# A change to a kernel

A Trainium2 kernel in Tile for eight cores. Each change is traced through the code before it is run; then its result is given, and at the end why.

## The inputs

From the reference program:

~~~python
kernel_name = 'mk_decoder_postln_d1_seqx_r2_c735e5'
~~~

The reference program's inputs, by name, type and shape, before any split over the cores:

~~~text
x: bfloat16 [16, 224, 512]
ctx_1024: bfloat16 [16, 750, 512]
L0_attn_Wq: bfloat16 [32, 32]
L0_attn_Wk: bfloat16 [32, 32]
L0_attn_Wv: bfloat16 [32, 32]
L0_attn_Wu: bfloat16 [512, 512]
L0_attn_bu: bfloat16 [512]
L0_xattn_Wq: bfloat16 [512, 512]
L0_xattn_bq: bfloat16 [512]
L0_xattn_Wk: bfloat16 [512, 512]
L0_xattn_bk: bfloat16 [512]
L0_xattn_Wv: bfloat16 [512, 512]
L0_xattn_bv: bfloat16 [512]
L0_ffn_wf: bfloat16 [512, 512]
L0_ffn_uf: bfloat16 [512, 512]
L0_ffn_bf: bfloat16 [512]
L0_ffn_wi: bfloat16 [512, 512]
L0_ffn_ui: bfloat16 [512, 512]
L0_ffn_bi: bfloat16 [512]
L0_ffn_wc: bfloat16 [512, 512]
L0_ffn_uc: bfloat16 [512, 512]
L0_ffn_bc: bfloat16 [512]
L0_ffn_wo: bfloat16 [512, 512]
L0_ffn_uo: bfloat16 [512, 512]
L0_ffn_bo: bfloat16 [512]
L0_ffn_in_c: bfloat16 [512]
~~~

## The kernel

This version passes the check below.

~~~python
from contextlib import ExitStack
import concourse.bass as bass
import concourse.tile as tile
from concourse import mybir
from concourse.kernels.custom_comms.mesh import tile_mesh_alltoall_device
from concourse.libnrt import PhysicalAddress, get_dma_mask_from_physical, logical_to_physical_core_id
F32 = mybir.dt.float32
BF = mybir.dt.bfloat16
AF = mybir.ActivationFunctionType
ALU = mybir.AluOpType
AX = mybir.AxisListType
GROUPS = [list(range(8))]
NEG = -1.0e30
D = 512
B = 224
HB = 112
T2 = 750
NB = 28
NENG = 8
def to_rank0(arm):
    dst = logical_to_physical_core_id(arm.logical - arm.logical % 8, arm.node_id_4)
    mask = get_dma_mask_from_physical(arm.pa.phys, dst)
    eng = [e for e in range(16) if mask >> e & 1][:NENG]
    assert len(eng) == NENG
    pa = PhysicalAddress.from_phys(dst)
    return pa.pnc, pa.rid, sum(1 << e for e in eng)
def input_shard_spec():
    return {}
def kernel(tc, ins, outs):
    nc = tc.nc
    out = outs[0]
    pid = nc.partition_id()
    pe, dve, act, pool = nc.tensor, nc.vector, nc.scalar, nc.gpsimd
    with (
        tc.sbuf_pool(name="consts", bufs=1) as cp,
        tc.sbuf_pool(name="work", bufs=2) as wp,
        tc.psum_pool(name="ps_s", bufs=2) as ps_s,
        tc.psum_pool(name="ps_m", bufs=2) as ps_m,
        tc.psum_pool(name="ps_z", bufs=1) as ps_z,
    ):
        early = ExitStack()
        ep = early.enter_context(tc.sbuf_pool(name="early", bufs=1))
        x = ins["x"]
        ctx = ins["ctx_1024"]
        dma = nc.sync
        def sb(shape, name, dt=BF, **kw):
            return cp.tile(shape, dt, name=name, **kw)
        xT = [sb([128, 4, 240], f"xT{p}") for p in range(2)]
        xn = [sb([128, 2, D], f"xn{p}") for p in range(2)]
        cT = [ep.tile([128, 4, 752], BF, name=f"cT{p}") for p in range(2)]
        cn = [ep.tile([128, 6, D], BF, name=f"cn{p}") for p in range(2)]
        def load_x(p):
            row = pid + 8 * p
            dma.dma_start_transpose(
                out=xT[p][:, :, 0:B], in_=x[bass.ds(row, 1), :, :].rearrange("o b d -> (o b) d")
            )
            dma.dma_start(
                out=xn[p][0:HB], in_=x[bass.ds(row, 1), :, :].rearrange("o (h p) d -> (o p) h d", p=HB)
            )
            for h in range(2):
                dma.dma_start(out=xn[p][HB:HB + 1, h, :], in_=ins["L0_attn_bu"][:].unsqueeze(0))
        def load_ctx_t(p):
            src = ctx[bass.ds(pid + 8 * p, 1), :, :].rearrange("o b d -> (o b) d")
            dma.dma_start_transpose(out=cT[p][:, :, 0:736], in_=src[0:736, :])
            dma.dma_start_transpose(out=cT[p][:, :, 736:752], in_=src[734:750, :])
        def load_ctx_n(p):
            src = ctx[bass.ds(pid + 8 * p, 1), :, :].rearrange("o b d -> (o b) d")
            dma.dma_start(out=cn[p][:, 0:5, :], in_=src[0:640, :].rearrange("(k p) d -> p k d", p=128))
            dma.dma_start(out=cn[p][0:110, 5, :], in_=src[640:750, :])
        slot = {"L0_attn_Wu": "sA", "L0_ffn_wo": "sA", "L0_xattn_Wq": "sB", "L0_ffn_uo": "sB"}
        def load_wT(name):
            t = sb([128, 4, D], "T_" + name, tag=slot.get(name, "T_" + name))
            dma.dma_start_transpose(out=t[:], in_=ins[name][:, :])
            return t
        def load_w(name):
            t = sb([128, 4, D], "N_" + name, tag=slot.get(name, "N_" + name))
            dma.dma_start(out=t[:], in_=ins[name][:, :].rearrange("(k p) d -> p k d", p=128))
            return t
        def load_col(name):
            t = sb([128, 4], "C_" + name)
            with nc.allow_non_contiguous_dma(reason="small bias"):
                dma.dma_start(out=t[:], in_=ins[name][:].rearrange("(k p) -> p k", p=128))
            return t
        w3 = sb([32, 3, 32], "w3")
        load_x(0)
        for i, n in enumerate(("L0_attn_Wq", "L0_attn_Wk", "L0_attn_Wv")):
            nc.scalar.dma_start(out=w3[:, i, :], in_=ins[n][:, :])
        wuT = load_wT("L0_attn_Wu")
        wq = load_w("L0_xattn_Wq")
        wk = load_w("L0_xattn_Wk")
        bq = load_col("L0_xattn_bq")
        load_x(1)
        gb = [load_col("L0_ffn_b" + g) for g in "ifc"]
        inc = load_col("L0_ffn_in_c")
        load_ctx_t(0)
        x1s = [[sb([128, D], f"x1_{p}{i}") for i in range(2)] for p in range(2)]
        for p in range(2):
            for i in range(2):
                dma.dma_start(out=x1s[p][i][HB:HB + 1, :], in_=ins["L0_xattn_bv"][:].unsqueeze(0))
        load_ctx_n(0)
        wvT = load_wT("L0_xattn_Wv")
        gW = [load_wT("L0_ffn_w" + g) for g in "ifc"]
        gU = [load_wT("L0_ffn_u" + g) for g in "ifc"]
        load_ctx_n(1)
        bo = sb([1, D], "bo")
        dma.dma_start(out=bo[:], in_=ins["L0_ffn_bo"][:].unsqueeze(0))
        load_ctx_t(1)
        onesr = sb([1, 128], "onesr")
        dve.memset(onesr[:], 1.0)
        warm = sb([1, 8], "warm")
        act.activation(warm[:], onesr[:, 0:8], AF.Exp)
        ident = sb([128, 128], "ident")
        pool.memset(ident[:], 0.0)
        pool.affine_select(out=ident[:], in_=ident[:], pattern=[[-1, 128]], base=0, channel_multiplier=1,
                           compare_op=ALU.not_equal, fill=1.0)
        id4 = sb([32, 4, 32], "id4")
        dve.memset(id4[:], 0.0)
        dve.tensor_copy(id4[:], ident[0:32, 0:32].unsqueeze(1).to_broadcast([32, 4, 32]))
        maskS = sb([HB, 4, HB], "maskS")
        dve.memset(maskS[:], 0.0)
        pool.affine_select(out=maskS[:], in_=maskS[:], pattern=[[0, 4], [-1, HB]], base=0, channel_multiplier=1,
                           compare_op=ALU.is_ge, fill=NEG)
        oh = sb([128, 4, 128], "oh")
        dve.memset(oh[:], 0.0)
        for r in range(4):
            pool.affine_select(out=oh[32 * r:32 * r + 32], in_=oh[32 * r:32 * r + 32], pattern=[[-1, 4], [0, 128]],
                               base=0, channel_multiplier=1, compare_op=ALU.not_equal, fill=1.0)
        identb = sb([128, 128], "identb")
        pool.memset(identb[:], 0.0)
        pool.affine_select(out=identb[:], in_=identb[:], pattern=[[-1, 128]], base=0, channel_multiplier=1,
                           compare_op=ALU.not_equal, fill=1.0)
        pool.affine_select(out=identb[:, 0:HB], in_=identb[:, 0:HB], pattern=[[0, HB]], base=-HB, channel_multiplier=1,
                           compare_op=ALU.not_equal, fill=1.0)
        mhalf = sb([128, 2], "mhalf", F32)
        dve.memset(mhalf[:], -0.5)
        xo, qT, yT, PT0, PT1, q2T, UT, nm = [], [], [], [], [], [], [], []
        for p in range(2):
            xo.append(ep.tile([HB, 2, 16, 33], BF, name=f"xo{p}"))
            dve.memset(xo[p][:, :, :, 32:33], 1.0)
            dve.memset(xT[p][:, :, B:240], 0.0)
            qT.append(sb([128, 4, 240], f"qT{p}"))
            dve.memset(qT[p][:, :, B:240], 0.0)
            PT0.append(ep.tile([HB, 2, 16, 128], BF, name=f"PT0{p}"))
            dve.memset(PT0[p][:, :, :, HB:128], 0.0)
            PT1.append(sb([HB, 16, 128], f"PT1{p}"))
            dve.memset(PT1[p][:, :, HB:128], 0.0)
            nm.append(sb([HB, 2, 4, 32], f"nm{p}"))
            dve.memset(nm[p][:], 0.0)
            for lst, nme in ((yT, "yT"), (q2T, "q2T"), (UT, "UT")):
                ts = []
                for i in range(2):
                    t = sb([128, 4, 128], f"{nme}{p}{i}")
                    dve.memset(t[:, :, HB:128], 0.0)
                    ts.append(t)
                lst.append(ts)
        zi = [0]
        zfree = [True]
        def misc(name, dt=F32, n=512, z=False):
            if z and zfree[0]:
                zi[0] ^= 1
                return ps_z.tile([128, n], dt, name=name, tag=f"Z{zi[0]}")
            return ps_m.tile([128, n], dt, name=name, tag="misc")
        def stile(name):
            return ps_s.tile([128, 2, 512], F32, name=name, tag="S")
        wqr = sb([32, 4, 32], "wqr")
        dve.tensor_copy(wqr[:], w3[:, 0, :].unsqueeze(1).to_broadcast([32, 4, 32]))
        aq = sb([128, 128], "aq")
        wv4 = sb([128, 128], "wv4")
        dve.memset(aq[:], 0.0)
        dve.memset(wv4[:], 0.0)
        pt = misc("pa")
        pe.matmul(pt[:, 0:32], lhsT=wqr[:].rearrange("p r c -> p (r c)"), rhs=w3[:, 1, :], start=True, stop=True)
        for r in range(4):
            q = slice(32 * r, 32 * r + 32)
            (dve.tensor_scalar if r % 2 else lambda o, i, s, _, __: act.activation(o, i, AF.Copy, scale=s))(
                aq[q, q], pt[q, 0:32], float(D) ** -0.5, None, ALU.mult)
        pt = misc("pv")
        pe.matmul(pt[:, 0:32], lhsT=id4[:].rearrange("p r c -> p (r c)"), rhs=w3[:, 2, :], start=True, stop=True)
        for r in range(4):
            q = slice(32 * r, 32 * r + 32)
            dve.tensor_copy(wv4[q, q], pt[q, 0:32])
        wvu = sb([128, 4, D], "wvu")
        def fold_self():
            for g in range(4):
                pt = misc("pvu", z=True)
                pe.matmul(pt[:], lhsT=wv4[:], rhs=wuT[:, g, :], start=True, stop=True)
                act.copy(wvu[:, g, :], pt[:])
                yield
        wa = sb([128, 4, D], "wa")
        bqk = sb([128, 4], "bqk", F32)
        def fold_xattn():
            for dc in range(4):
                pt = misc("pwa", z=True)
                for k in range(4):
                    pe.matmul(pt[:], lhsT=wq[:, k, dc * 128:dc * 128 + 128], rhs=wk[:, k, :], start=(k == 0), stop=(k == 3))
                act.copy(wa[:, dc, :], pt[:])
                yield
            pt = misc("pbq", z=True)
            for dc in range(4):
                for k in range(4):
                    pe.matmul(pt[:, dc:dc + 1], lhsT=wk[:, k, dc * 128:dc * 128 + 128], rhs=bq[:, k:k + 1],
                              start=(k == 0), stop=(k == 3))
            dve.tensor_copy(bqk[:], pt[:, 0:4])
        gbs = sb([128, 3, 4], "gbs", F32)
        GS = (2.0, 2.0, 4.0)
        def prep_gates():
            for q in range(3):
                tc.keep_in_program_order(pool.tensor_scalar(gbs[:, q, :], gb[q][:], GS[q], None, ALU.mult))
            tc.keep_in_program_order(dve.tensor_scalar(gU[2][:], gU[2][:], 2.0, None, ALU.mult))
        last_pow = {}
        def layernorm(dst, src, tag):
            st = wp.tile([HB, 6], F32, name="st_" + tag)
            mv = wp.tile([HB, 2], F32, name="mv_" + tag)
            rs = wp.tile([HB, 1], F32, name="rs_" + tag)
            dve.bn_stats(st[:], src)
            dve.bn_aggr(mv[:], st[:])
            dve.tensor_scalar(rs[:], mv[:, 1:2], 1e-5, None, ALU.add)
            last_pow[tag] = pool.tensor_tensor(rs[:], rs[:], mhalf[0:HB, 0:1], ALU.pow)
            if tag == "a":
                dve.tensor_scalar(dst, src, mv[:, 0:1], rs[:], ALU.subtract, ALU.mult)
            else:
                nb = wp.tile([HB, 1], F32, name="nb_" + tag)
                dve.scalar_tensor_tensor(nb[:], mv[:, 0:1], -1.0, rs[:], ALU.mult, ALU.mult)
                act.activation(dst, src, AF.Identity, bias=nb[:], scale=rs[:])
        snd = [sb([128, 8, 4, NB], f"snd{p}", tag=f"snd{p}") for p in range(2)]
        rcv = [sb([128, 8, 4, NB], f"rcv{p}") for p in range(2)]
        def self_attention(p, z, side=iter(())):
            pool.tensor_copy(xo[p][:, :, :, 0:32], xn[p][0:HB].rearrange("p i (h c) -> p i h c", c=32))
            for gg in range(2):
                pt = misc("pq", z=z)
                for g2 in range(2):
                    pe.matmul(pt[:, g2 * B:(g2 + 1) * B], lhsT=aq[:], rhs=xT[p][:, gg * 2 + g2, 0:B], start=True, stop=True)
                act.copy(qT[p][:, gg * 2:gg * 2 + 2, 0:B], pt[:, 0:2 * B].rearrange("p (g b) -> p g b", g=2))
                yield
            nmp = wp.tile([HB, 2, 4, 4], F32, name="nmp")
            nmT = wp.tile([128, 2, HB], BF, name="nmT")
            def row_max(ib, jb, u):
                S = stile("S")
                diag = ib == jb
                if diag:
                    for r2 in range(2):
                        pe.matmul(S[:, r2, 0:448], lhsT=ident[0:HB, :], rhs=maskS[:].rearrange("p g j -> p (g j)"),
                                  start=True, stop=False, skip_group_check=True)
                for g in range(4):
                    for r2 in range(2):
                        q = slice(32 * (2 * u + r2), 32 * (2 * u + r2) + 32)
                        pe.matmul(S[:, r2, g * HB:(g + 1) * HB],
                                  lhsT=qT[p][q, g, ib * HB:ib * HB + 128],
                                  rhs=xT[p][q, g, jb * HB:(jb + 1) * HB],
                                  start=(not diag and g == 0), stop=True, skip_group_check=True)
                sv = S[0:HB, :, 0:448].rearrange("p r (g j) -> p r g j", g=4)
                dst = nm[p][:, 0, 2 * u:2 * u + 2, 0:4] if ib == 0 else nmp[:, jb, 2 * u:2 * u + 2, :]
                dve.tensor_reduce(dst, sv, axis=AX.X, op=ALU.max, negate=True)
            def max_T(ib):
                if ib:
                    dve.tensor_tensor(nm[p][:, 1, :, 0:4], nmp[:, 0], nmp[:, 1], ALU.min)
                ptb = misc("pnm", BF, 1024, z=z)
                pe.transpose(ptb[:, 0:HB], nm[p][:, ib].rearrange("p r g -> p (r g)"), ident[0:HB, 0:HB])
                dve.tensor_copy(nmT[:, ib, :], ptb[:, 0:HB])
            def exps(ib, jb, u):
                S = stile("S2")
                for g in range(4):
                    for r2 in range(2):
                        q = slice(32 * (2 * u + r2), 32 * (2 * u + r2) + 32)
                        pe.matmul(S[:, r2, g * HB:(g + 1) * HB],
                                  lhsT=xT[p][q, g, jb * HB:jb * HB + 128],
                                  rhs=qT[p][q, g, ib * HB:(ib + 1) * HB],
                                  start=(g == 0), stop=False, skip_group_check=True)
                    for r2 in range(2):
                        q = slice(32 * (2 * u + r2), 32 * (2 * u + r2) + 32)
                        pe.matmul(S[:, r2, g * HB:(g + 1) * HB], lhsT=oh[q, g, :], rhs=nmT[q, ib, :],
                                  start=False, stop=True, skip_group_check=True)
                sv = S[0:HB, :, 0:448].rearrange("p r (g j) -> p r g j", g=4)
                if jb == 0:
                    dst = PT0[p][:, ib, 8 * u:8 * u + 8, 0:HB]
                else:
                    dst = PT1[p][:, 8 * u:8 * u + 8, 0:HB]
                act.activation(dst.rearrange("p (r g) i -> p r g i", r=2), sv, AF.Exp)
                if ib == jb:
                    pool.affine_select(out=dst, in_=dst, pattern=[[0, 8], [1, HB]], base=0, channel_multiplier=-1,
                                       compare_op=ALU.is_ge, fill=0.0)
            def values(ib):
                Y = stile("Y")
                for r in range(4):
                    for g in range(4):
                        h, q = 4 * g + r, 4 * r + g
                        o = Y[:, h // 8, (h % 8) * 33:(h % 8) * 33 + 33]
                        first = r == 0 and g in (0, 2)
                        pe.matmul(o, lhsT=PT0[p][:, ib, q, :], rhs=xo[p][:, 0, h, :],
                                  start=first, stop=(ib == 0), skip_group_check=True)
                        if ib:
                            pe.matmul(o, lhsT=PT1[p][:, q, :], rhs=xo[p][:, 1, h, :],
                                      start=False, stop=True, skip_group_check=True)
                yv = Y[0:HB, :, 0:264].rearrange("p t (h c) -> p t h c", c=33)
                rec = wp.tile([HB, 2, 8], F32, name="rec")
                dve.reciprocal(rec[:], yv[:, :, :, 32])
                yn = wp.tile([HB, 2, 8, 32], BF, name="yn")
                dve.tensor_tensor(yn[:], yv[:, :, :, 0:32], rec[:].unsqueeze(3).to_broadcast([HB, 2, 8, 32]), ALU.mult)
                ptb = misc("pyt", BF, 1024, z=z)
                ynf = yn[:].rearrange("p t h c -> p (t h c)")
                for g in range(4):
                    pe.transpose(ptb[:, g * HB:(g + 1) * HB], ynf[:, g * 128:(g + 1) * 128], ident[0:HB, 0:HB])
                act.copy(yT[p][ib][:, :, 0:HB], ptb[:, 0:4 * HB].rearrange("p (g b) -> p g b", g=4))
            row_max(0, 0, 0)
            yield
            row_max(0, 0, 1)
            yield
            row_max(1, 1, 0)
            max_T(0)
            yield
            row_max(1, 1, 1)
            yield
            exps(0, 0, 0)
            yield
            row_max(1, 0, 0)
            yield
            exps(0, 0, 1)
            yield
            row_max(1, 0, 1)
            yield
            max_T(1)
            values(0)
            yield
            for jb in (1, 0):
                for u in range(2):
                    exps(1, jb, u)
                    yield
                    next(side, None)
                    yield
            values(1)
            yield
        def out_proj(p, ib, z):
            pt = misc("po", z=z)
            pe.matmul(pt[:], lhsT=identb[0:HB + 1, :], rhs=xn[p][0:HB + 1, ib, :], start=True, stop=False)
            for g in range(4):
                pe.matmul(pt[:], lhsT=yT[p][ib][:, g, :], rhs=wvu[:, g, :], start=False, stop=(g == 3))
            layernorm(x1s[p][ib][0:HB, :], pt[0:HB, :], "a")
        def cross_attention(p, ib, z=False):
            x1 = x1s[p][ib]
            x1T = wp.tile([128, 4, HB], BF, name="x1T")
            ptb = misc("pxt", BF, 1024, z=z)
            for k in range(4):
                pe.transpose(ptb[:, k * HB:(k + 1) * HB], x1[0:HB, k * 128:(k + 1) * 128], ident[0:HB, 0:HB])
            act.copy(x1T[:], ptb[:, 0:4 * HB].rearrange("p (k b) -> p k b", k=4))
            yield
            pt = misc("pq2", z=z)
            for dc in range(4):
                for k in range(4):
                    pe.matmul(pt[:, dc * HB:(dc + 1) * HB], lhsT=wa[:, k, dc * 128:(dc + 1) * 128], rhs=x1T[:, k, :],
                              start=(k == 0), stop=(k == 3))
            qt = q2T[p][ib]
            dve.tensor_tensor(qt[:, :, 0:HB], pt[:, 0:4 * HB].rearrange("p (k b) -> p k b", k=4),
                              bqk[:].unsqueeze(2).to_broadcast([128, 4, HB]), ALU.add)
            yield
            S = stile("Sx")
            for k in range(4):
                pe.matmul(S[:, 0, :], lhsT=qt[:, k, :], rhs=cT[p][:, k, 0:512], start=(k == 0), stop=(k == 3), skip_group_check=True)
                pe.matmul(S[:, 1, 0:224], lhsT=qt[:, k, :], rhs=cT[p][:, k, 512:736], start=(k == 0), stop=(k == 3), skip_group_check=True)
                pe.matmul(S[:, 1, 224:238], lhsT=qt[:, k, :], rhs=cT[p][:, k, 738:752], start=False, stop=(k == 3), skip_group_check=True)
            sv = S[0:HB].rearrange("p t j -> p (t j)")[:, 0:T2]
            nmx = wp.tile([HB, 1], F32, name="nmx")
            dve.tensor_reduce(nmx[:], sv, axis=AX.X, op=ALU.max, negate=True)
            P = wp.tile([HB, 768], BF, name="P")
            sm = wp.tile([HB, 1], F32, name="sm")
            act.activation(P[:, 0:T2], sv, AF.Exp, bias=nmx[:], accum_out=sm[:])
            rr = wp.tile([HB, 1], F32, name="rr")
            dve.reciprocal(rr[:], sm[:])
            dve.tensor_scalar(P[:, 0:T2], P[:, 0:T2], rr[:], None, ALU.mult)
            yield
            ptb = misc("pR", BF, 1024, z=z)
            for c in range(6):
                w = 128 if c < 5 else 110
                pe.transpose(ptb[0:w, c * HB:(c + 1) * HB], P[:, c * 128:c * 128 + w], ident[0:HB, 0:HB])
            PT2 = wp.tile([128, 6, HB], BF, name="PT2")
            dve.tensor_copy(PT2[:, 0:3, :], ptb[:, 0:3 * HB].rearrange("p (k b) -> p k b", k=3))
            act.copy(PT2[:, 3:5, :], ptb[:, 3 * HB:5 * HB].rearrange("p (k b) -> p k b", k=2))
            dve.tensor_copy(PT2[0:110, 5, :], ptb[0:110, 5 * HB:6 * HB])
            yield
            pt = misc("pu", z=z)
            for dc in range(4):
                for c in range(6):
                    w = 128 if c < 5 else 110
                    pe.matmul(pt[:, dc * HB:(dc + 1) * HB], lhsT=cn[p][0:w, c, dc * 128:(dc + 1) * 128], rhs=PT2[0:w, c, :],
                              start=(c == 0), stop=(c == 5))
            act.copy(UT[p][ib][:, :, 0:HB], pt[:, 0:4 * HB].rearrange("p (g b) -> p g b", g=4))
            yield
            pt = misc("pxo", z=z)
            pe.matmul(pt[:], lhsT=identb[0:HB + 1, :], rhs=x1[0:HB + 1, :], start=True, stop=False)
            for k in range(4):
                pe.matmul(pt[:], lhsT=UT[p][ib][:, k, :], rhs=wvT[:, k, :], start=False, stop=(k == 3))
            x2 = wp.tile([HB, D], BF, name="x2")
            layernorm(x2[:], pt[0:HB, :], "b")
            yield
            ptb = misc("px2", BF, 1024, z=z)
            for k in range(4):
                pe.transpose(ptb[:, k * HB:(k + 1) * HB], x2[:, k * 128:(k + 1) * 128], ident[0:HB, 0:HB])
            act.copy(snd[p][:, 4 * ib:4 * ib + 4].rearrange("p s k b -> p k s b"),
                     ptb[:, 0:4 * HB].rearrange("p (k s b) -> p k s b", k=4, s=4))
            yield
        def exchange(p):
            tc.hold_ready_signals(GROUPS, last_pow["b"].ins)
            tile_mesh_alltoall_device(
                tc,
                rcv[p][:].rearrange("p r k b -> p r (k b)"),
                snd[p][:].rearrange("p r k b -> p r (k b)"),
                replica_groups=GROUPS,
            )
        XP = [sb([128, 2, 6, 8, NB], f"XP{p}") for p in range(2)]
        def gate_inputs(p, t0, t1):
            n = (t1 - t0) * NB
            ts = slice(t0, t1)
            for hf in range(2):
                for q in range(3):
                    pt = misc("pg")
                    for o2 in range(2):
                        oc = 2 * hf + o2
                        for k in range(4):
                            pe.matmul(pt[:, o2 * n:(o2 + 1) * n], lhsT=gW[q][:, k, oc * 128:(oc + 1) * 128],
                                      rhs=rcv[p][:, ts, k, :], start=(k == 0), stop=(k == 3))
                    if q == 1:
                        for o2 in range(2):
                            act.activation(XP[p][:, hf, q * 2 + o2, ts, :].rearrange("p t b -> p (t b)"), pt[:, o2 * n:(o2 + 1) * n],
                                           AF.Identity, bias=gbs[:, q, 2 * hf + o2:2 * hf + o2 + 1], scale=GS[q])
                    else:
                        dve.scalar_tensor_tensor(
                            XP[p][:, hf, q * 2:q * 2 + 2, ts, :].rearrange("p o t b -> p o (t b)"),
                            pt[:, 0:2 * n].rearrange("p (o n) -> p o n", o=2), GS[q],
                            gbs[:, q, 2 * hf:2 * hf + 2].unsqueeze(2).to_broadcast([128, 2, n]), ALU.mult, ALU.add)
                    yield
        state = {}
        def scan_init():
            for hf in range(2):
                G = wp.tile([128, 4, 2, NB], F32, name=f"G{hf}")
                sbf = wp.tile([128, 2, NB], BF, name=f"sb{hf}")
                src = inc[:, 2 * hf:2 * hf + 2].unsqueeze(2).to_broadcast([128, 2, NB])
                tc.keep_in_program_order(dve.tensor_scalar(G[:, 3], src, 2.0, None, ALU.mult))
                tc.keep_in_program_order(dve.tensor_scalar(sbf[:], src, 2.0, None, ALU.mult))
                state[hf] = (G, sbf)
        def scan(p):
            for t in range(8):
                Z = [ps_z.tile([128, 512], F32, name=f"Zs{hf}", tag=f"Z{hf}")[:, 0:6 * NB].rearrange("p (q b) -> p q b", b=NB)
                     for hf in range(2)]
                for hf in range(2):
                    pe.matmul(Z[hf], lhsT=ident[:], rhs=XP[p][:, hf, :, t, :], start=True, stop=False, skip_group_check=True)
                def mm(hf, ks, qs=range(3)):
                    for q in qs:
                        for o2 in range(2):
                            oc = 2 * hf + o2
                            for k in ks:
                                pe.matmul(Z[hf][:, q * 2 + o2, :], lhsT=gU[q][:, k, oc * 128:(oc + 1) * 128],
                                          rhs=state[k // 2][1][:, k % 2, :], start=False, stop=(k == 3), skip_group_check=True)
                mm(0, (0, 1))
                mm(1, (0, 1), (0,))
                mm(0, (2, 3))
                mm(1, (0, 1), (1, 2))
                mm(1, (2, 3))
                for hf in range(2):
                    G = state[hf][0]
                    act.activation(G[:, 0:3], Z[hf].rearrange("p (q o) b -> p q o b", q=3), AF.Tanh, scale=0.25)
                    ab = wp.tile([128, 2, 2, NB], F32, name=f"ab{hf}")
                    dve.scalar_tensor_tensor(ab[:].rearrange("p q o b -> p (q o b)"), G[:, 0:2].rearrange("p q o b -> p (q o b)"), 1.0,
                                             G[:, 2:4].rearrange("p q o b -> p (q o b)"), ALU.add, ALU.mult)
                    Gn = wp.tile([128, 4, 2, NB], F32, name=f"G{hf}")
                    sbf = wp.tile([128, 2, NB], BF, name=f"sb{hf}")
                    dve.scalar_tensor_tensor(sbf[:], ab[:, 1], 0.5, ab[:, 0], ALU.mult, ALU.add)
                    if p == 0 or t < 7:
                        dve.scalar_tensor_tensor(Gn[:, 3], ab[:, 1], 0.5, ab[:, 0], ALU.mult, ALU.add)
                    state[hf] = (Gn, sbf)
                yield
        rp = {}
        def repack(p):
            rp[p] = sb([128, 4, 8, NB], f"rp{p}")
            pool.tensor_copy(rp[p][:], rcv[p][:].rearrange("p t k b -> p k t b"))
        H = []
        def rows(rt, k):
            return rp[rt // 2][:, k, (rt % 2) * 4:(rt % 2) * 4 + 4, :].rearrange("p t b -> p (t b)")
        def out_pre(p):
            repack(p)
            H.append(stile("H"))
            yield
            for rt in (2 * p, 2 * p + 1):
                hv = H[p][:, rt % 2, 0:448].rearrange("p (t o b) -> p t o b", t=4, o=4)
                for oc in range(4):
                    for k in range(4):
                        pe.matmul(hv[:, :, oc, :], lhsT=woT[:, k, oc * 128:(oc + 1) * 128], rhs=rows(rt, k),
                                  start=(oc == 0 and k == 0), stop=(k == 3), skip_group_check=True)
                    yield
        Y = {}
        def residual(rt):
            yp = misc("yp") if rt < 2 else ps_z.tile([128, 512], F32, name="yp", tag=f"Z{3 - rt}")
            Y[rt] = yp
            for k in range(4):
                pe.matmul(yp[0:HB, k * 128:(k + 1) * 128], lhsT=rows(rt, k), rhs=ident[:],
                          start=(k == 0), stop=False, skip_group_check=True)
        def seq(*gens):
            for g in gens:
                yield from g
        def call(f, *a):
            f(*a)
            yield
        def run(*pairs, until=None):
            live = [[g, n] for g, n in pairs]
            while live:
                if until:
                    for _ in range(until[1]):
                        next(until[0], None)
                for e in list(live):
                    for _ in range(e[1]):
                        if next(e[0], live) is live:
                            live.remove(e)
                            break
        head = self_attention(0, False)
        for _ in range(4):
            next(head)
        run((head, 1), (seq(fold_self(), fold_xattn()), 1))
        woT = load_wT("L0_ffn_wo")
        uoT = load_wT("L0_ffn_uo")
        side = seq(call(out_proj, 1, 0, True), cross_attention(1, 0, True))
        filler = self_attention(1, True, side)
        run(
            (seq(call(out_proj, 0, 0, False), cross_attention(0, 0)), 1),
            (seq(call(out_proj, 0, 1, False), cross_attention(0, 1)), 1),
            until=(filler, 2),
        )
        exchange(0)
        zfree[0] = False
        prep_gates()
        scan_init()
        for _ in gate_inputs(0, 0, 2):
            pass
        def second():
            yield from filler
            a = side
            b = seq(call(out_proj, 1, 1, False), cross_attention(1, 1))
            for _ in a:
                yield
                if next(b, a) is a:
                    break
                yield
            yield from b
            exchange(1)
            tc.keep_in_program_order(dve.tensor_scalar(uoT[:], uoT[:], 0.5, None, ALU.mult))
            yield
            yield from out_pre(0)
            yield from gate_inputs(1, 0, 2)
        run((scan(0), 1), (seq(gate_inputs(0, 2, 4), gate_inputs(0, 4, 8)), 3), (second(), 3))
        run((scan(1), 1), (seq(gate_inputs(1, 2, 4), gate_inputs(1, 4, 8)), 3), (out_pre(1), 1))
        early.close()
        with tc.sbuf_pool(name="outp", bufs=1) as op:
            every = op.tile([HB, 4, 8, D], BF, name="every")
            cu = ps_z.tile([128, 512], F32, name="cu", tag="Z0")[:, 0:4 * NB].rearrange("p (o b) -> p o b", o=4)
            for oc in range(4):
                pe.matmul(cu[:, oc, :], lhsT=bo[:, oc * 128:(oc + 1) * 128], rhs=onesr[:, 0:NB],
                          start=(oc == 0), stop=False, skip_group_check=True)
            for k in range(4):
                for oc in range(4):
                    pe.matmul(cu[:, oc, :], lhsT=uoT[:, k, oc * 128:(oc + 1) * 128], rhs=state[k // 2][1][:, k % 2, :],
                              start=False, stop=(k == 3), skip_group_check=True)
            cs = sb([128, 4, NB], "cs", F32)
            dve.tensor_copy(cs[:], cu)
            with tc.collective(replica_groups=GROUPS, shared_outs=[every[:]], sems=4) as cc:
                for rt in range(4):
                    if rt == 0:
                        for r in range(4):
                            residual(r)
                    nh = 2 if rt == 0 else 1
                    no = 4 // nh
                    hv = H[rt // 2][:, rt % 2, 0:448].rearrange("p (t n) -> p t n", t=4)
                    hs = wp.tile([128, 4, 4, NB], F32, name="hs")
                    hh = wp.tile([128, 4, 4, NB], BF, name="hh")
                    st = wp.tile([HB, nh, 6], F32, name=f"st_c{nh}")
                    for i in range(nh):
                        o = slice(i * no, (i + 1) * no)
                        n = slice(i * no * NB, (i + 1) * no * NB)
                        dve.tensor_tensor(hs[:, :, o, :].rearrange("p t o b -> p t (o b)"), hv[:, :, n],
                                          cs[:, o, :].rearrange("p o b -> p (o b)").unsqueeze(1).to_broadcast([128, 4, no * NB]),
                                          ALU.add)
                        act.activation(hh[:, o].rearrange("p o t b -> p t o b"), hs[:, :, o, :], AF.Tanh)
                        for oc in range(o.start, o.stop):
                            pe.matmul(Y[rt][0:HB, oc * 128:(oc + 1) * 128], lhsT=hh[:, oc].rearrange("p t b -> p (t b)"),
                                      rhs=ident[:], start=False, stop=True, skip_group_check=True)
                        dve.bn_stats(st[:, i, :], Y[rt][0:HB, i * no * 128:(i + 1) * no * 128])
                    mv = wp.tile([HB, 2], F32, name="mv_c")
                    rs = wp.tile([HB, 1], F32, name="rs_c")
                    nb = wp.tile([HB, 1], F32, name="nb_c")
                    dve.bn_aggr(mv[:], st[:].rearrange("p h s -> p (h s)"))
                    pool.tensor_scalar(rs[:], mv[:, 1:2], 1e-5, None, ALU.add)
                    pool.tensor_tensor(rs[:], rs[:], mhalf[0:HB, 0:1], ALU.pow)
                    fin = wp.tile([HB, D], BF, name=f"fin{rt}")
                    dve.scalar_tensor_tensor(nb[:], mv[:, 0:1], -1.0, rs[:], ALU.mult, ALU.mult)
                    act.activation(fin[:], Y[rt][0:HB, :], AF.Identity, bias=nb[:], scale=rs[:])
                    for arm in tc.SwitchCoreId([mybir.EngineType.Pool, mybir.EngineType.SP]):
                        rank = arm.logical % 8
                        to, rid, mask = to_rank0(arm)
                        cc.remote_dma(every[:, rt, rank], fin[:], remote_sem=cc.sems[rt], pid=to, routing_id=rid,
                                      dma_engine_mask=mask)
                        if rank == 0:
                            cc.wait_inc(cc.sems[rt], 8 * NENG, acquire=[every[:, rt]])
                            for t4 in range(4):
                                dma.dma_start(
                                    out=out[rt * 4 + t4, :, :].rearrange("(r b) d -> b r d", b=NB),
                                    in_=every[t4 * NB:(t4 + 1) * NB, rt],
                                )
~~~

## The check

Each version is built for the chip and then run in the instruction-level simulator with its race detector on. The run must end, and the outputs must be finite and agree with the reference within bounds. A version can fail by a data race, a semaphore race, a deadlock, NaN or inf, wrong values, a read of memory that it has not written, or a refusal by the build. The simulator fills memory that was never written with NaN and refuses most reads of bytes that still belong to an earlier tile. Tile gives a tile its slot at its first write; tiles of one tag take their slots in the order in which the code first writes them, while other ready work may be reordered; a deadlock over slots is found when the kernel is built. The race detector takes semaphore waits and drains, with what follows from them, as order. Queue order serves between TensorE's matmuls and transposes, except in the row-tile case below; on another engine it does not order a compute instruction's write after an earlier compute instruction's read, whatever the distance. It also counts as data races, when nothing orders them, two engines on one PSUM bank and 32-partition quadrant, reads included; two matmuls from different row tiles of one tiling mode into one bank and quadrant; and two Pool instructions in which different Q7 cores both read or both write the same 16 partitions, the cores being counted from each operand's start partition. A wait on an engine's compute instruction covers its earlier compute instructions. Most reads of SBUF or PSUM bytes last written under another tensor's name are refused, padding included.

## Change 1, to the kernel above

~~~diff
--- before.py
+++ after.py
@@ -214,7 +214,7 @@
             rs = wp.tile([HB, 1], F32, name="rs_" + tag)
             dve.bn_stats(st[:], src)
             dve.bn_aggr(mv[:], st[:])
-            dve.tensor_scalar(rs[:], mv[:, 1:2], 1e-5, None, ALU.add)
+            pool.tensor_scalar(rs[:], mv[:, 1:2], 1e-5, None, ALU.add)
             last_pow[tag] = pool.tensor_tensor(rs[:], rs[:], mhalf[0:HB, 0:1], ALU.pow)
             if tag == "a":
                 dve.tensor_scalar(dst, src, mv[:, 0:1], rs[:], ALU.subtract, ALU.mult)
@@ -487,11 +487,16 @@
                     yield
         Y = {}
         def residual(rt):
-            yp = misc("yp") if rt < 2 else ps_z.tile([128, 512], F32, name="yp", tag=f"Z{3 - rt}")
-            Y[rt] = yp
+            if rt == 0:
+                Y[rt] = [misc("yp")[0:HB, 0:256], misc("yp")[0:HB, 0:256]]
+            elif rt < 3:
+                Y[rt] = [ps_z.tile([128, 512], F32, name="yp", tag=f"Z{2 - rt}")[0:HB, :]]
+            else:
+                Y[rt] = [misc("yp")[0:HB, :]]
+            n = 4 // len(Y[rt])
             for k in range(4):
-                pe.matmul(yp[0:HB, k * 128:(k + 1) * 128], lhsT=rows(rt, k), rhs=ident[:],
-                          start=(k == 0), stop=False, skip_group_check=True)
+                pe.matmul(Y[rt][k // n][:, k % n * 128:(k % n + 1) * 128], lhsT=rows(rt, k), rhs=ident[:],
+                          start=(k % n == 0), stop=False, skip_group_check=True)
         def seq(*gens):
             for g in gens:
                 yield from g
@@ -530,6 +535,8 @@
             pass
         def second():
             yield from filler
+            tc.keep_in_program_order(dve.tensor_scalar(uoT[:], uoT[:], 0.5, None, ALU.mult))
+            yield
             a = side
             b = seq(call(out_proj, 1, 1, False), cross_attention(1, 1))
             for _ in a:
@@ -539,7 +546,6 @@
                 yield
             yield from b
             exchange(1)
-            tc.keep_in_program_order(dve.tensor_scalar(uoT[:], uoT[:], 0.5, None, ALU.mult))
             yield
             yield from out_pre(0)
             yield from gate_inputs(1, 0, 2)
@@ -561,7 +567,7 @@
             with tc.collective(replica_groups=GROUPS, shared_outs=[every[:]], sems=4) as cc:
                 for rt in range(4):
                     if rt == 0:
-                        for r in range(4):
+                        for r in range(3):
                             residual(r)
                     nh = 2 if rt == 0 else 1
                     no = 4 // nh
@@ -577,9 +583,9 @@
                                           ALU.add)
                         act.activation(hh[:, o].rearrange("p o t b -> p t o b"), hs[:, :, o, :], AF.Tanh)
                         for oc in range(o.start, o.stop):
-                            pe.matmul(Y[rt][0:HB, oc * 128:(oc + 1) * 128], lhsT=hh[:, oc].rearrange("p t b -> p (t b)"),
+                            pe.matmul(Y[rt][i][:, (oc - o.start) * 128:(oc - o.start + 1) * 128], lhsT=hh[:, oc].rearrange("p t b -> p (t b)"),
                                       rhs=ident[:], start=False, stop=True, skip_group_check=True)
-                        dve.bn_stats(st[:, i, :], Y[rt][0:HB, i * no * 128:(i + 1) * no * 128])
+                        dve.bn_stats(st[:, i, :], Y[rt][i])
                     mv = wp.tile([HB, 2], F32, name="mv_c")
                     rs = wp.tile([HB, 1], F32, name="rs_c")
                     nb = wp.tile([HB, 1], F32, name="nb_c")
@@ -588,16 +594,28 @@
                     pool.tensor_tensor(rs[:], rs[:], mhalf[0:HB, 0:1], ALU.pow)
                     fin = wp.tile([HB, D], BF, name=f"fin{rt}")
                     dve.scalar_tensor_tensor(nb[:], mv[:, 0:1], -1.0, rs[:], ALU.mult, ALU.mult)
-                    act.activation(fin[:], Y[rt][0:HB, :], AF.Identity, bias=nb[:], scale=rs[:])
+                    act.activation(fin[:, 0:D // nh], Y[rt][0], AF.Identity, bias=nb[:], scale=rs[:])
+                    if nh == 2:
+                        dve.tensor_scalar(fin[:, D // 2:D], Y[rt][1], mv[:, 0:1], rs[:], ALU.subtract, ALU.mult)
+                        residual(3)
                     for arm in tc.SwitchCoreId([mybir.EngineType.Pool, mybir.EngineType.SP]):
                         rank = arm.logical % 8
-                        to, rid, mask = to_rank0(arm)
-                        cc.remote_dma(every[:, rt, rank], fin[:], remote_sem=cc.sems[rt], pid=to, routing_id=rid,
-                                      dma_engine_mask=mask)
-                        if rank == 0:
-                            cc.wait_inc(cc.sems[rt], 8 * NENG, acquire=[every[:, rt]])
+                        if rank or rt > 1:
+                            to, rid, mask = to_rank0(arm)
+                            cc.remote_dma(every[:, rt, rank], fin[:], remote_sem=cc.sems[rt], pid=to, routing_id=rid,
+                                          dma_engine_mask=mask)
+                        if rank:
+                            continue
+                        if rt == 0:
+                            cc.wait_entry_barrier(synchronizes=[every[:]])
+                        if rt < 2:
+                            for t4 in range(4):
+                                dma.dma_start(out=out[rt * 4 + t4, 0:NB, :], in_=fin[t4 * NB:(t4 + 1) * NB])
+                        for r in ((), (0, 1), (2,), (3,))[rt]:
+                            r0 = 1 if r < 2 else 0
+                            cc.wait_inc(cc.sems[r], (8 - r0) * NENG, acquire=[every[:, r]])
                             for t4 in range(4):
                                 dma.dma_start(
-                                    out=out[rt * 4 + t4, :, :].rearrange("(r b) d -> b r d", b=NB),
-                                    in_=every[t4 * NB:(t4 + 1) * NB, rt],
+                                    out=out[r * 4 + t4, r0 * NB:, :].rearrange("(r b) d -> b r d", b=NB),
+                                    in_=every[t4 * NB:(t4 + 1) * NB, r, r0:8],
                                 )
~~~

### Trace

1. The hunks, in order.
   - `layernorm`: the add of 1e-5 moves from `dve` to `pool`; touches `rs`, `mv` (SBUF, [112,1] F32).
   - `residual`: `Y[rt]` becomes a list; rt 0 takes two `misc` tiles, rt 1 takes Z1, rt 2 takes Z0, rt 3 takes one `misc` tile.
   - `second`: the 0.5 scaling of `uoT` moves from after `exchange(1)` to after `yield from filler`, with one added `yield`.
   - Tail: `residual(0..2)` run at first, `residual(3)` after rt 0's normalisation.
   - Tail: matmul and `bn_stats` index `Y[rt][i]`.
   - Tail: `fin` for rt 0 is written half by ScalarE and half by VectorE.
   - Exchange: rank 0 skips its own send for rt 0 and 1, stores its `fin` straight to `out`, calls `wait_entry_barrier`, and the waits and gathers are regrouped over `cc.sems[0..3]`.

2. `pool.tensor_scalar(rs[:], mv[:, 1:2], 1e-5, None, ALU.add)`. Is the operand legal for GpSimd? `mv` and `rs` come from `wp`, an SBUF pool, and PSUM is not touched. `mv` is written by `dve.bn_aggr` just before, under that name. The next Pool instruction, the `pow`, reads `rs`; the Trainium skill's GPSIMD page warns that consecutive Pool instructions are no barrier between cores. All operands start at partition 0 and span 112 partitions, so core k reads what core k wrote, and the dependency on `rs` is also traced by Tile. `last_pow[tag]` still holds the `pow`, so `hold_ready_signals` receives the same kind of instruction. The value is the same fp32 sum. Closed.

3. PSUM slots. `ps_s` holds 2 x 2 banks, `ps_m` 2, `ps_z` 2 (Z0, Z1): eight, unchanged. Before the tail the `misc` users end with `gate_inputs(1, ...)`, each consumed in its own step. `residual(0)` first-writes two `misc` tiles and fills both slots. `residual(1)` takes Z1, last held by scan(1)'s `Zs1` at t=7 and freed after the tanh. `residual(2)` takes Z0, last held by `cu`.
   Could `residual(2)` block on the PE queue something `cu` needs? `cu` is read only by `dve.tensor_copy(cs[:], cu)`, and its matmuls precede `residual` in the code. The copy needs nothing later on PE. No cycle.

4. `residual(3)` needs a third `misc` slot. Do the readers of rt 0's first tile wait on PE work behind it? Its accessors are residual(0) k=0,1, the hh matmuls for oc=0,1, `bn_stats(st[:,0,:], Y[0][0])` and `act.activation(fin[:, 0:256], Y[0][0], ...)`. All are written in the code before `residual(3)`, and the ScalarE read depends on `nb`, hence on `bn_stats` of both halves, hence on the oc=2,3 matmuls, which also precede. The slot frees; rt 3's bank is then written after a release wait. `Y[1]` and `Y[2]` lie in other slots. No deadlock.

5. Accumulation by hand. rt 0: n = 2; k=0 writes `Y[0][0][:,0:128]` with start, k=1 writes 128:256, k=2 writes `Y[0][1][:,0:128]` with start, k=3 128:256. Each start clears bits in its own bank only. The later hh matmuls use i=0, o=0..1, columns 0 and 128 of tile 0; i=1, o=2..3, (oc-2)*128 of tile 1. For rt 1: n=4, one start at k=0, columns 0..511, i=0, o=0..3. rt 3 is the same. List lengths 2,1,1,1 match `nh`. Every column is written before `start=False` adds to it. Values are kept.

6. Bank collisions. Formerly one bank held both halves; now ScalarE reads `Y[0][0]` and VectorE reads `Y[0][1]`, in different banks. The rt 0 matmuls into tile 1 may run while VectorE does `bn_stats` on tile 0, again two banks. `residual(3)` writes tile 0's bank only after its release. Closed by the two separate `misc("yp")` calls.

7. `fin` for rt 0. ScalarE computes rs*Y - mean*rs into columns 0:256; VectorE computes (Y - mean)*rs into 256:512, with one PSUM tensor and two F32 [112,1] scalars. That is legal and equal up to rounding. `bn_stats` sees [112,256] per half, as before, and 512 for the others. `D // nh` is 512 for rt 1..3, so all columns are written before any DMA reads `fin`.

8. `uoT` scaling. `uoT` is loaded before `filler` exists, into slot sB, after `wq`'s last use in `fold_xattn`. The scaling still runs once, and its sole reader is the `cu` group after both scans. Its DMA transpose precedes `exchange(0)` in the code, so the earlier scaling cannot wait on a later collective. The additional `yield` shifts interleaving by one step. Can that strand a `misc` tile? Each `misc` tile of `cross_attention`, `out_proj` and `gate_inputs` is written and evacuated between two yields. `H[0]` is taken in `out_pre(0)` after all `Sx` and `Y` tiles of p=1; `H[1]` takes the second S slot afterwards. Order between those is unchanged.

9. Semaphore counts. For rt 0 and 1 the condition `if rank or rt > 1` leaves ranks 1..7 sending: 7 x 8 = 56, and rank 0 waits `(8 - 1) * NENG` = 56. For rt 2 and 3 all eight send, 64, and `(8 - 0) * NENG` = 64. The tuple `((), (0, 1), (2,), (3,))[rt]` waits on each semaphore once: none at rt 0, two at rt 1. Each semaphore has one round of increments, so no other mix reaches the total.

10. Unwritten memory. On rank 0 `every[:, 0:2, 0]` is never filled. The store reads `every[t4*28:..., r, 1:8]` for r 0 and 1, which skips it. For r = 2, 3 it reads 0:8, filled by all ranks. The destination `out[r*4+t4, 28:, :]` has 196 rows = 7 x 28, shape [28,7,512], matching. Rows 0:28 come from `fin[t4*NB:(t4+1)*NB]`, [28,512], with `rt*4+t4` for rt 0 and 1. All 224 rows of each of 16 entries are covered once, disjointly. `fin` and `every` share dtype BF, so no cast arises on the SP queue.

11. Does waiting at rt 1 inside the arm hang anyone? Rank 0 stalls Pool and SP until ranks 1..7 have sent rt 0 and rt 1. Their sends need the entry barrier and their own scans; after `exchange(1)` they need no data from rank 0. Rank 0's ready signal belongs to the collective's entry, ahead of these waits. No cross-core cycle shows.

12. Entry barrier. Rank 0 no longer sends at rt 0, so it calls `cc.wait_entry_barrier(synchronizes=[every[:]])` once; the other ranks still meet the barrier by their first `remote_dma`, as in the passing code. The bodies of these calls are not printed, and the Trainium skill does not say how they count. Rank 0's sends to itself at rt 2 and 3 come after its explicit wait. Nothing printed contradicts it, though this is the least certain place.

13. Weighing. No fault was found in slots, banks, counts or coverage. The riskiest new access is rank 0's gather of `every` with its own slots unwritten, closed by `every[t4 * NB:(t4 + 1) * NB, r, r0:8]` with `r0 = 1` for r < 2 and the wait for 56. The remaining doubt is the unseen barrier call. The forecast is that the version passes.

Verdict before the run: it passes the check (chance of passing: 76 in 100).

### Result

The version passed the check.

## Why change 1 passed

A near version read memory that it had not written, or went out of bounds:

~~~text
concourse.bass_interp.WorkerFailure: Worker process crashed during simulation: 1 (exit code 1)
Worker 1 raised ValueError: fin0_2965: access pattern [[14336, 4], [1, 14336]] at element offset 0, with 2-byte elements, spans bytes [0, 28672) of each partition, counted from the tensor's first byte there, but the tensor's bytes there are [0, 1024). On trn2 a run past the end does not wrap into the next partition: it lands on whatever is allocated after the tensor in the same one. Keep the access inside the tensor, or allocate one tensor that covers the whole range
~~~

From that version to this one:

~~~diff
--- before.py
+++ after.py
@@ -601,16 +601,21 @@
                     for arm in tc.SwitchCoreId([mybir.EngineType.Pool, mybir.EngineType.SP]):
                         rank = arm.logical % 8
-                        if rank:
+                        if rank or rt > 1:
                             to, rid, mask = to_rank0(arm)
                             cc.remote_dma(every[:, rt, rank], fin[:], remote_sem=cc.sems[rt], pid=to, routing_id=rid,
                                           dma_engine_mask=mask)
+                        if rank:
                             continue
                         if rt == 0:
                             cc.wait_entry_barrier(synchronizes=[every[:]])
-                        dma.dma_start(out=out[rt * 4:rt * 4 + 4, 0:NB, :], in_=fin[:].rearrange("(t b) d -> t b d", t=4))
-                        cc.wait_inc(cc.sems[rt], 7 * NENG, acquire=[every[:, rt]])
-                        for t4 in range(4):
-                            dma.dma_start(
-                                out=out[rt * 4 + t4, NB:, :].rearrange("(r b) d -> b r d", b=NB),
-                                in_=every[t4 * NB:(t4 + 1) * NB, rt, 1:8],
-                            )
+                        if rt < 2:
+                            for t4 in range(4):
+                                dma.dma_start(out=out[rt * 4 + t4, 0:NB, :], in_=fin[t4 * NB:(t4 + 1) * NB])
+                        for r in ((), (0, 1), (2,), (3,))[rt]:
+                            r0 = 1 if r < 2 else 0
+                            cc.wait_inc(cc.sems[r], (8 - r0) * NENG, acquire=[every[:, r]])
+                            for t4 in range(4):
+                                dma.dma_start(
+                                    out=out[r * 4 + t4, r0 * NB:, :].rearrange("(r b) d -> b r d", b=NB),
+                                    in_=every[t4 * NB:(t4 + 1) * NB, r, r0:8],
+                                )
~~~

The place most easily broken is rank 0's direct store of its own rows. `fin` is [112, 512] with one row per partition. The near version viewed it as `fin[:].rearrange("(t b) d -> t b d", t=4)`, which puts t in dim 0 with a step of 28 partitions and b in a later dim. The message reports pattern `[[14336, 4], [1, 14336]]`: 28 × 512 = 14336 elements, so each run is 28672 bytes in a partition where the tensor has 1024.

The rule, in the Trainium skill's SBUF and DMA pages, is that partitions come from dim 0 alone; the message states the half that bites here, that a run past the tensor's end stays in the same partition. The passing version uses `in_=fin[t4 * NB:(t4 + 1) * NB]` under `for t4 in range(4)`: dim 0 is 28 consecutive partitions, 512 elements each.

The second risk is the part of `every` that nobody fills, `every[:, 0:2, 0]`. `in_=every[t4 * NB:(t4 + 1) * NB, r, r0:8]` with `r0 = 1` skips it, and the declared count is 7 × 8 = 56 for those two semaphores and 64 for the other two. The `cc.wait_inc` calls themselves hold no engine: each only declares a count, and this core's later accesses of the buffers in `acquire` await it. Here those are the gathers, so the wait falls on the SP queue that issues them.

On a chip. No chip run of this version is shown, and a pass in the simulator leaves that open.

The trace in hindsight. The forecast was right. Step 10 decided it: coverage, the shape [28, 512] and the skipped slots recount correctly, though it did not raise the partition-step hazard that broke the near version. Step 9's 56 and 64 also hold.

Step 11 is false in "Rank 0 stalls Pool and SP until ranks 1..7 have sent": the declaration executes nothing by default and stalls neither engine; rank 0's later accesses of `every[:, r]` wait, here the gathers issued from SP, and Pool is not held. Its finding of no hang stands.

Step 8 holds: `L0_ffn_uo` and `L0_xattn_Wq` both map to sB, and `uoT` is loaded after the run that ends `fold_xattn`.

Step 12 rested on unprinted bodies; the pass settles that doubt for the simulator.

To carry over. When a DMA reads an SBUF tile that packs several row blocks along partitions, check that dim 0 alone walks the partitions, and that a gather skips slots whose sender was removed while its count falls to match.
